# A change to a kernel

A Trainium2 kernel in raw Bass. Each change is traced through the code before it is run; then its result is given, and at the end why.

## The inputs

From the reference program:

~~~python
kernel_name = 'mk_dlrm_tower_d1_rec_r8_291c66'
~~~

The reference program's inputs, by name, type and shape:

~~~text
dense_ctx: float32 [512, 16]
ids: int32 [512, 39]
tbl_0: float32 [12500, 16]
tbl_1: float32 [12500, 16]
tbl_2: float32 [1000, 16]
tbl_3: float32 [1250, 16]
tbl_4: float32 [12500, 16]
tbl_5: float32 [125000, 16]
tbl_6: float32 [1000, 16]
tbl_7: float32 [1250, 16]
tbl_8: float32 [1250, 16]
tbl_9: float32 [1000, 16]
tbl_10: float32 [1250, 16]
tbl_11: float32 [1000, 16]
tbl_12: float32 [12500, 16]
tbl_13: float32 [12500, 16]
tbl_14: float32 [12500, 16]
tbl_15: float32 [1250, 16]
tbl_16: float32 [1000, 16]
tbl_17: float32 [12500, 16]
tbl_18: float32 [1000, 16]
tbl_19: float32 [125000, 16]
tbl_20: float32 [12500, 16]
tbl_21: float32 [1250, 16]
tbl_22: float32 [12500, 16]
tbl_23: float32 [125000, 16]
tbl_24: float32 [125000, 16]
tbl_25: float32 [1250, 16]
tbl_26: float32 [1000, 16]
tbl_27: float32 [1250, 16]
tbl_28: float32 [1000, 16]
tbl_29: float32 [1250, 16]
tbl_30: float32 [125000, 16]
tbl_31: float32 [1250, 16]
tbl_32: float32 [12500, 16]
tbl_33: float32 [125000, 16]
tbl_34: float32 [1000, 16]
tbl_35: float32 [1250, 16]
tbl_36: float32 [125000, 16]
tbl_37: float32 [12500, 16]
tbl_38: float32 [12500, 16]
W_top1: float32 [272, 512]
b_top1: float32 [512]
W_top2: float32 [512, 256]
b_top2: float32 [256]
W_top3: float32 [256, 1]
L0_rec_w0: float32 [39, 39, 128]
L0_rec_w1: float32 [39, 64, 128]
L0_rec_w2: float32 [39, 64, 128]
L0_rec_b0: float32 [128]
L0_rec_b1: float32 [128]
L0_rec_b2: float32 [128]
~~~

## The kernel

This version passes the check below.

~~~python
from contextlib import ExitStack
import numpy as np
import concourse.bass as bass
from concourse import mybir
P = 128
B = 512
F = 39
D = 16
S = 128
HALF = S // 2
DENSE = 16
H1, H2 = 512, 256
CB = 32
N = CB * D
NCH = B // CB
QUAD = 32
FPT = P // QUAD
GAT = -(-F // FPT)
LAST = (F - FPT * (GAT - 1)) * QUAD
GBUF = 3
DELTAS = (F + 1) // 2
DPT = P // F
T0 = -(-DELTAS // DPT)
R0 = DPT * F
R0_LAST = (DPT - (DPT * T0 - DELTAS)) * F
ROWS = F + FPT * (-(-(DELTAS - 1) // FPT))
G0 = -(-T0 // 2)
G1 = GAT
RING = 8
HRING = 4
EARLY = 6
LAST_EARLY = 4
RELU0_AFTER = (2, 2, 4)
PIECES = ((0, 3), (3, 6), (6, 10))
SPLIT = {"L0": (1,), "L2": (1, 3, 6, 8), "L1": (1, 3, 5, 7, 9)}
ON_DVE = {}
FIRST_GATHERS = {("L1", 1): 3, ("L1", 4): 3, ("L1", 7): 4}
GATHERS_AFTER = {("L0", 0): 2, ("L2", 1): 4, ("L1", 2): 2, ("L2", 6): 2}
ALU = mybir.AluOpType
ACT = mybir.ActivationFunctionType
AX = mybir.AxisListType
F32 = mybir.dt.float32
F32R = mybir.dt.float32r
I32 = mybir.dt.int32
def early_of(i):
    return LAST_EARLY if i == NCH - 1 else EARLY
def stages_of(i):
    out = []
    early = early_of(i)
    if i < NCH:
        out.append((i, "L0", range(G0)))
    if i >= 1:
        out.append((i - 1, "L2", range(early)))
    if i < NCH:
        out.append((i, "L1", range(G1)))
    if i >= 1:
        out.append((i - 1, "L2", range(early, G1)))
    return out
def finish_order(kind, gs):
    out = []
    for g in gs:
        if g not in SPLIT[kind]:
            out.append(g)
        if g - 1 in gs and g - 1 in SPLIT[kind]:
            out.append(g - 1)
    if gs[-1] in SPLIT[kind]:
        out.append(gs[-1])
    return out
STAGES = [x for i in range(NCH + 1) for x in stages_of(i)]
ORDER = [(c, kind, g) for c, kind, gs in STAGES for g in gs]
NUMBER = {x: n + 1 for n, x in enumerate(ORDER)}
DONE = {x: n + 1 for n, x in enumerate((c, kind, g) for c, kind, gs in STAGES for g in finish_order(kind, gs))}
SPLITS = [x for x in ORDER if x[2] in SPLIT[x[1]]]
SPLIT_NUMBER = {x: n + 1 for n, x in enumerate(SPLITS)}
POOL_NUMBER = {x: n + 1 for n, x in enumerate(x for x in SPLITS if x[1:] not in ON_DVE)}
DVE_NUMBER = {x: n + 1 for n, x in enumerate(x for x in SPLITS if x[1:] in ON_DVE)}
LOWS_AFTER = {}
for i in range(NCH + 1):
    for c, kind, gs in stages_of(i):
        for g in gs:
            if (c, kind, g) in DVE_NUMBER:
                at = NUMBER[c, kind, g] + ON_DVE[kind, g]
                if i >= NCH - 1:
                    at = min(at, NUMBER[c, kind, gs[-1]])
                LOWS_AFTER.setdefault(at, []).append((c, kind, g))
def slot(c, kind, g):
    return (NUMBER[c, kind, g] - 1) % RING
def split_slot(c, kind, g):
    return (SPLIT_NUMBER[c, kind, g] - 1) % HRING
def shape_of(kind, g):
    if kind == "L0":
        return (R0_LAST, 1) if g == G0 - 1 else (R0, 2)
    return (LAST, 2) if g == G1 - 1 else (P, 2)
def whole(kind):
    return [g for g in range(G1) if g not in SPLIT[kind]]
def gathers_after(i, kind, g):
    return FIRST_GATHERS.get((kind, g), 0) if i == 0 else GATHERS_AFTER.get((kind, g), 0)
def stage_end(c, kind):
    return max(DONE[c, kind, g] for g in range(G0 if kind == "L0" else G1))
def tower_kernel(nc, ids, offsets, table, w0a, w0b, w1, w1_split, w2, w2_split, biases, wt1, bt1, wt2, bt2, wt3, ctxT, out):
    with ExitStack() as ctx:
        def sb(name, shape, dt=F32):
            return ctx.enter_context(nc.sbuf_tensor(name, shape, dt))
        def psum(name, shape, dt=F32):
            return ctx.enter_context(nc.psum_tensor(name, shape, dt))
        def sem(name):
            return ctx.enter_context(nc.semaphore(name))
        ids_sb = sb("ids_sb", [P, NCH, GAT], I32)
        offsets_sb = sb("offsets_sb", [P, GAT], I32)
        index = sb("index", [P, NCH, GAT], I32)
        gat = sb("gat", [P, GBUF, GAT, D])
        x0_dram = nc.dram_tensor("x0_rows", [NCH, ROWS, N], F32, kind="Internal")
        x0base = sb("x0base", [R0, N])
        spread0 = sb("spread0", [P, T0, N])
        spread = sb("spread", [P, 2, G1, N])
        w0_sb = sb("w0_sb", [R0, T0, S])
        w1_sb = sb("w1_sb", [P, 2 * len(whole("L1")), S])
        w2_sb = sb("w2_sb", [P, 2 * len(whole("L2")), S])
        high_w = {k: sb(f"high_w_{k}", [P, 2 * len(SPLIT[k]), S], F32R) for k in SPLIT}
        low_w = {k: sb(f"low_w_{k}", [P, 2 * len(SPLIT[k]), S], F32R) for k in SPLIT}
        wide1, wide2 = 2 * len(SPLIT["L1"]) * S, 2 * len(SPLIT["L2"]) * S
        n1, n2 = -(-wide1 // N), -(-wide2 // N)
        w1_part = spread[:, 1, 0:n1, :].rearrange("p g n -> p (g n)")[:, 0:wide1]
        w2_part = spread[:, 1, n1:n1 + n2, :].rearrange("p g n -> p (g n)")[:, 0:wide2]
        bias_sb = sb("bias_sb", [S, 3])
        prod = sb("prod", [P, RING, 2, N])
        w0_mirror = prod[0:R0, 0, :, :].rearrange("p k n -> p (k n)")[:, 0:T0 * S]
        high = sb("high", [P, HRING, 2, N], F32R)
        low = sb("low", [P, HRING, 2, N], F32R)
        r01 = sb("r01", [P, N])
        r2 = sb("r2", [P, N])
        logit01 = sb("logit01", [P, B])
        logit2 = sb("logit2", [P, B])
        ctx_sb = sb("ctx_sb", [DENSE, B])
        wt1_sb = sb("wt1_sb", [P, 2, H1])
        wt1c_sb = sb("wt1c_sb", [DENSE, H1])
        bt1_sb = sb("bt1_sb", [P, H1 // P])
        wt2_sb = sb("wt2_sb", [P, H1 // P, H2])
        bt2_sb = sb("bt2_sb", [P, H2 // P])
        wt3_sb = sb("wt3_sb", [P, H2 // P])
        y_sb = sb("y_sb", [1, B])
        h1 = spread0[:, 0:H1 // P, :]
        h2 = spread0[:, H1 // P:H1 // P + H2 // P, :]
        base = psum("base", [P, N])
        x1 = psum("x1", [P, 2, N])
        x2 = psum("x2", [P, 2, N])
        z0 = psum("z0", [P, N])
        z1 = psum("z1", [P, N])
        z2 = psum("z2", [P, N])
        h1_sum = (z0, x1[:, 0, :], x1[:, 1, :], base)
        h2_sum = (z1, x2[:, 0, :])
        ids_in = sem("ids_in")
        index_ready = sem("index_ready")
        w0_in = sem("w0_in")
        w1_in = sem("w1_in")
        w2_in = sem("w2_in")
        bias_in = sem("bias_in")
        top_in = sem("top_in")
        gathered = [sem(f"gathered{b}") for b in range(GBUF)]
        x0_stored = [sem(f"x0_stored{b}") for b in range(2)]
        base_in = sem("base_in")
        base_ready = sem("base_ready")
        spread0_first = sem("spread0_first")
        spread0_in = sem("spread0_in")
        spread_in = [[sem(f"spread_in{p}_{b}") for b in range(2)] for p in range(len(PIECES))]
        w0_folded = sem("w0_folded")
        high_w_ready = sem("high_w_ready")
        low_w_ready = sem("low_w_ready")
        prod_done = sem("prod_done")
        high_ready = sem("high_ready")
        pool_low = sem("pool_low")
        dve_low = sem("dve_low")
        mm_done = sem("mm_done")
        x1_ready = sem("x1_ready")
        x2_ready = sem("x2_ready")
        r0_ready = sem("r0_ready")
        r1_ready = sem("r1_ready")
        r2_ready = sem("r2_ready")
        summed01 = sem("summed01")
        summed2 = sem("summed2")
        h1_done = sem("h1_done")
        h1_ready = sem("h1_ready")
        h2_done = sem("h2_done")
        h2_ready = sem("h2_ready")
        y_done = sem("y_done")
        y_ready = sem("y_ready")
        out_written = sem("out_written")
        block = ctx.enter_context(nc.Block())
        @block.sync
        def _(sp):
            def store_x0(c):
                sp.wait_ge(gathered[c % GBUF], 16 * GAT * (c // GBUF + 1))
                done = x0_stored[c % 2]
                first = x0_dram[c, 0:1, 0:1]
                full = GAT - 1
                sp.dma_start(bass.AP(first.tensor, first.offset, [[D, P], [FPT * N, full], [1, D]]),
                             gat[:, c % GBUF, 0:full, :]).then_inc(done, 16)
                tail = x0_dram[c, FPT * full:FPT * full + 1, 0:1]
                sp.dma_start(bass.AP(tail.tensor, tail.offset, [[D, LAST], [1, D]]),
                             gat[0:LAST, c % GBUF, full, :]).then_inc(done, 16)
                again = x0_dram[c, F:F + 1, 0:1]
                many = (ROWS - F) // FPT
                sp.dma_start(bass.AP(again.tensor, again.offset, [[D, P], [FPT * N, many], [1, D]]),
                             gat[:, c % GBUF, 0:many, :]).then_inc(done, 16)
            def load_base(c):
                sp.wait_ge(x0_stored[c % 2], 48 * (c // 2 + 1))
                if c >= 1:
                    sp.wait_ge(base_ready, c)
                row = x0_dram[c, 0:1, 0:1]
                for j in range(DPT):
                    sp.dma_start(x0base[j * F:(j + 1) * F, :], bass.AP(row.tensor, row.offset, [[N, F], [1, N]])
                                 ).then_inc(base_in, 16)
            def load_spread0(c, at, end, done):
                if c >= 1:
                    sp.wait_ge(prod_done, NUMBER[c - 1, "L0", G0 - 1])
                for j in range(DPT):
                    many = min(end, DELTAS - j * T0) - at
                    row = x0_dram[c, j * T0 + at:j * T0 + at + 1, 0:1]
                    src = bass.AP(row.tensor, row.offset, [[N, F], [1, many * N]])
                    sp.dma_start(spread0[j * F:(j + 1) * F, at:at + many, :].rearrange("p t n -> p (t n)"), src
                                 ).then_inc(done, 16)
            def load_spread(c, p):
                at, end = PIECES[p]
                if c == 1 and p == 0:
                    sp.wait_ge(low_w_ready, 3)
                if c >= 2:
                    sp.wait_ge(prod_done, NUMBER[c - 2, "L2", end - 1])
                for q in range(FPT):
                    many = min(end, F - q * G1) - at
                    row = x0_dram[c, q * G1 + at:q * G1 + at + 1, 0:1]
                    src = bass.AP(row.tensor, row.offset, [[0, QUAD], [1, many * N]])
                    sp.dma_start(spread[q * QUAD:(q + 1) * QUAD, c % 2, at:at + many, :].rearrange("p g n -> p (g n)"),
                                 src).then_inc(spread_in[p][c % 2], 16)
            sp.dma_start(ids_sb[:, :, :], ids).then_inc(ids_in, 16)
            sp.dma_start(offsets_sb[:, :], offsets).then_inc(ids_in, 16)
            sp.dma_start(w0_sb[:, :, :], w0a).then_inc(w0_in, 16)
            sp.dma_start(w0_mirror, w0b).then_inc(w0_in, 16)
            sp.dma_start(bias_sb[:, :], biases).then_inc(bias_in, 16)
            sp.dma_start(w1_part, w1_split).then_inc(w1_in, 16)
            sp.dma_start(w2_part, w2_split).then_inc(w2_in, 16)
            sp.dma_start(w1_sb[:, :, :], w1).then_inc(w1_in, 16)
            sp.dma_start(w2_sb[:, :, :], w2).then_inc(w2_in, 16)
            store_x0(0)
            load_base(0)
            load_spread0(0, 0, 2, spread0_first)
            load_spread0(0, 2, T0, spread0_in)
            for p in range(len(PIECES)):
                load_spread(0, p)
            store_x0(1)
            load_base(1)
            load_spread0(1, 0, T0, spread0_in)
            for p in range(len(PIECES)):
                load_spread(1, p)
            sp.dma_start(wt1_sb[:, :, :], wt1[0:2 * P, :].rearrange("(t p) n -> p t n", p=P)).then_inc(top_in, 16)
            sp.dma_start(wt1c_sb[:, :], wt1[2 * P:, :]).then_inc(top_in, 16)
            sp.dma_start(bt1_sb[:, :], bt1).then_inc(top_in, 16)
            sp.dma_start(wt2_sb[:, :, :], wt2.rearrange("(t p) n -> p t n", p=P)).then_inc(top_in, 16)
            sp.dma_start(bt2_sb[:, :], bt2).then_inc(top_in, 16)
            sp.dma_start(wt3_sb[:, :], wt3).then_inc(top_in, 16)
            sp.dma_start(ctx_sb[:, :], ctxT).then_inc(top_in, 16)
            store_x0(2)
            for i in range(1, NCH - 1):
                load_base(i + 1)
                load_spread0(i + 1, 0, T0, spread0_in)
                for p in range(len(PIECES)):
                    load_spread(i + 1, p)
                if i + 2 < NCH:
                    store_x0(i + 2)
            sp.wait_ge(y_ready, 1)
            sp.dma_start(out.rearrange("b o -> o b"), y_sb[:, :]).then_inc(out_written, 16)
            sp.wait_ge(out_written, 16)
        @block.gpsimd
        def _(pool):
            def gather(c, j):
                if j == 0 and c >= GBUF:
                    old = c - GBUF
                    pool.wait_ge(x0_stored[old % 2], 48 * (old // 2 + 1))
                rows = LAST if j == GAT - 1 else P
                pool.indirect_dma_start(
                    out=gat[0:rows, c % GBUF, j, :], out_offset=None, in_=table,
                    in_offset=bass.IndirectOffsetOnAxis(ap=index[0:rows, c, j:j + 1], axis=0),
                ).then_inc(gathered[c % GBUF], 16)
            def take_low(c, kind, g):
                pool.wait_ge(high_ready, SPLIT_NUMBER[c, kind, g])
                rows, k = shape_of(kind, g)
                h = split_slot(c, kind, g)
                pool.tensor_tensor(low[0:rows, h, 0:k, :], prod[0:rows, slot(c, kind, g), 0:k, :],
                                   high[0:rows, h, 0:k, :].bitcast(F32), ALU.subtract).then_inc(pool_low, 1)
            pool.wait_ge(ids_in, 32)
            pool.tensor_tensor(index[:, :, :], ids_sb[:, :, :],
                               offsets_sb[:, :].unsqueeze(1).to_broadcast([P, NCH, GAT]), ALU.add
                               ).then_inc(index_ready, 1)
            pool.wait_ge(index_ready, 1)
            for c in range(2):
                for j in range(GAT):
                    gather(c, j)
            for i in range(NCH + 1):
                ahead = [(i + 2, j) for j in range(GAT)] if i + 2 < NCH else []
                for c, kind, gs in stages_of(i):
                    for g in gs:
                        if (c, kind, g) in POOL_NUMBER:
                            take_low(c, kind, g)
                        for _ in range(gathers_after(i, kind, g)):
                            if ahead:
                                gather(*ahead.pop(0))
                assert not ahead
        @block.scalar
        def _(act):
            def split_weights(kind, rows, w):
                act.activation(high_w[kind][0:rows, :, :].rearrange("p t s -> p (t s)"), w, ACT.Copy
                               ).then_inc(high_w_ready, 1)
            def take_base(c):
                act.wait_ge(base_in, 16 * DPT * (c + 1))
                if c >= 1:
                    act.wait_ge(prod_done, NUMBER[c - 1, "L0", G0 - 1])
                act.activation(base[0:R0, :], x0base[:, :], ACT.Copy).then_inc(base_ready, 1)
            def take_high(c, kind, g):
                n = SPLIT_NUMBER[c, kind, g]
                act.wait_ge(prod_done, NUMBER[c, kind, g])
                if n > HRING:
                    act.wait_ge(mm_done, DONE[SPLITS[n - 1 - HRING]])
                rows, k = shape_of(kind, g)
                act.activation(high[0:rows, split_slot(c, kind, g), 0:k, :],
                               prod[0:rows, slot(c, kind, g), 0:k, :], ACT.Copy).then_inc(high_ready, 1)
            def copies(to, z, layer, tile, ready):
                if tile == 0:
                    parts = [(0, HALF, 0), (HALF, S, 0)]
                else:
                    parts = [(q * QUAD, (q + 1) * QUAD, (q + 1) % 2 * QUAD) for q in range(FPT)]
                for at, end, k in parts:
                    act.activation(to[at:end, tile, :], z[k:k + end - at, :], ACT.Relu,
                                   bias=bias_sb[k:k + end - at, layer:layer + 1]).then_inc(ready, 1)
            def relu0(c, part):
                if part == 0:
                    act.wait_ge(mm_done, stage_end(c, "L0"))
                    if c >= 1:
                        act.wait_ge(prod_done, NUMBER[c - 1, "L1", G1 - 1])
                if part < 2:
                    copies(x1, z0, 0, part, x1_ready)
                    return
                if c >= 1:
                    act.wait_ge(summed01, c)
                act.activation(r01[0:HALF, :], z0[HALF:S, :], ACT.Relu,
                               bias=bias_sb[HALF:S, 0:1]).then_inc(r0_ready, 1)
            def relu1(c, part):
                if part == 0:
                    act.wait_ge(mm_done, stage_end(c, "L1"))
                    if c >= 1:
                        act.wait_ge(prod_done, NUMBER[c - 1, "L2", G1 - 1])
                if part < 2:
                    copies(x2, z1, 1, part, x2_ready)
                    return
                act.activation(r01[HALF:S, :], z1[HALF:S, :], ACT.Relu,
                               bias=bias_sb[HALF:S, 1:2]).then_inc(r1_ready, 1)
            def relu2(c):
                act.wait_ge(mm_done, stage_end(c, "L2"))
                if c >= 1:
                    act.wait_ge(summed2, c)
                act.activation(r2[:, :], z2[:, :], ACT.Relu, bias=bias_sb[:, 2:3]).then_inc(r2_ready, 1)
            act.wait_ge(w0_folded, 1)
            split_weights("L0", R0, w0_sb[:, 2 * SPLIT["L0"][0]:2 * SPLIT["L0"][0] + 2, :].rearrange("p t s -> p (t s)"))
            act.wait_ge(w1_in, 32)
            split_weights("L1", P, w1_part)
            act.wait_ge(w2_in, 32)
            split_weights("L2", P, w2_part)
            act.wait_ge(bias_in, 16)
            take_base(0)
            for i in range(NCH + 1):
                if i >= 1:
                    for part in range(3):
                        relu1(i - 1, part)
                if i == NCH:
                    relu2(NCH - 2)
                for c, kind, gs in stages_of(i):
                    for g in gs:
                        if (c, kind, g) in SPLIT_NUMBER:
                            take_high(c, kind, g)
                        if kind == "L0" and g == G0 - 1 and i >= 2:
                            relu2(i - 2)
                        if kind == "L2" and i < NCH:
                            for part in range(3):
                                if g == RELU0_AFTER[part]:
                                    relu0(i, part)
                        if kind == "L1" and g == 3 and i + 1 < NCH:
                            take_base(i + 1)
                    if kind == "L0" and i == 0:
                        for part in range(3):
                            relu0(i, part)
            relu2(NCH - 1)
            act.wait_ge(top_in, 16 * 7)
            for m in range(H1 // P):
                act.wait_ge(h1_done, m + 1)
                act.activation(h1[:, m, :], h1_sum[m][:, :], ACT.Relu,
                               bias=bt1_sb[:, m:m + 1]).then_inc(h1_ready, 1)
            for m in range(H2 // P):
                act.wait_ge(h2_done, m + 1)
                act.activation(h2[:, m, :], h2_sum[m][:, :], ACT.Relu,
                               bias=bt2_sb[:, m:m + 1]).then_inc(h2_ready, 1)
            act.wait_ge(y_done, 1)
            act.activation(y_sb[:, :], z0[0:1, :], ACT.Copy).then_inc(y_ready, 1)
        @block.vector
        def _(dve):
            def free_slot(c, kind, g):
                n = NUMBER[c, kind, g] - RING
                if n < 1:
                    return
                old = ORDER[n - 1]
                if old in DVE_NUMBER:
                    dve.wait_ge(dve_low, DVE_NUMBER[old])
                elif old in POOL_NUMBER:
                    dve.wait_ge(pool_low, POOL_NUMBER[old])
                else:
                    dve.wait_ge(mm_done, DONE[old])
            def product0(c, g):
                if g == 0:
                    dve.wait_ge(base_ready, c + 1)
                    if c == 0:
                        dve.wait_ge(spread0_first, 16 * DPT)
                    else:
                        dve.wait_ge(spread0_in, 16 * DPT * (c + 1))
                if c == 0 and g == 1:
                    dve.wait_ge(spread0_in, 16 * DPT)
                free_slot(c, "L0", g)
                rows, k = shape_of("L0", g)
                dve.tensor_tensor(prod[0:rows, slot(c, "L0", g), 0:k, :], spread0[0:rows, 2 * g:2 * g + k, :],
                                  base[0:rows, :].unsqueeze(1).to_broadcast([rows, k, N]),
                                  ALU.mult).then_inc(prod_done, 1)
            def product(c, kind, g):
                x, ready = (x1, x1_ready) if kind == "L1" else (x2, x2_ready)
                if g == 0:
                    dve.wait_ge(ready, (2 + FPT) * (c + 1))
                for p, (at, _) in enumerate(PIECES):
                    if g == at and kind == "L1":
                        dve.wait_ge(spread_in[p][c % 2], 16 * FPT * (c // 2 + 1))
                free_slot(c, kind, g)
                rows, k = shape_of(kind, g)
                dve.tensor_tensor(prod[0:rows, slot(c, kind, g), :, :],
                                  spread[0:rows, c % 2, g, :].unsqueeze(1).to_broadcast([rows, k, N]),
                                  x[0:rows, :, :], ALU.mult).then_inc(prod_done, 1)
            def sum01(c):
                dve.wait_ge(r0_ready, c + 1)
                dve.wait_ge(r1_ready, c + 1)
                dve.tensor_reduce(logit01[:, c * CB:(c + 1) * CB], r01[:, :].rearrange("p (b d) -> p b d", d=D),
                                  AX.X, ALU.add).then_inc(summed01, 1)
            def sum2(c):
                dve.wait_ge(r2_ready, c + 1)
                dve.tensor_reduce(logit2[:, c * CB:(c + 1) * CB], r2[:, :].rearrange("p (b d) -> p b d", d=D),
                                  AX.X, ALU.add).then_inc(summed2, 1)
            def take_low(c, kind, g):
                dve.wait_ge(high_ready, SPLIT_NUMBER[c, kind, g])
                rows, k = shape_of(kind, g)
                h = split_slot(c, kind, g)
                dve.tensor_tensor(low[0:rows, h, 0:k, :], prod[0:rows, slot(c, kind, g), 0:k, :],
                                  high[0:rows, h, 0:k, :].bitcast(F32), ALU.subtract).then_inc(dve_low, 1)
            def split_weights(kind, rows, w, done):
                dve.wait_ge(high_w_ready, done)
                dve.tensor_tensor(low_w[kind][0:rows, :, :].rearrange("p t s -> p (t s)"), w,
                                  high_w[kind][0:rows, :, :].rearrange("p t s -> p (t s)").bitcast(F32),
                                  ALU.subtract).then_inc(low_w_ready, 1)
            dve.wait_ge(w0_in, 32)
            w0_all = w0_sb[:, :, :].rearrange("p t s -> p (t s)")
            dve.tensor_tensor(w0_all, w0_all, w0_mirror, ALU.add).then_inc(w0_folded, 1)
            split_weights("L0", R0, w0_sb[:, 2 * SPLIT["L0"][0]:2 * SPLIT["L0"][0] + 2, :].rearrange("p t s -> p (t s)"), 1)
            split_weights("L1", P, w1_part, 2)
            split_weights("L2", P, w2_part, 3)
            for i in range(NCH + 1):
                for c, kind, gs in stages_of(i):
                    for g in gs:
                        if kind == "L0":
                            product0(c, g)
                        else:
                            product(c, kind, g)
                        for x in LOWS_AFTER.get(NUMBER[c, kind, g], ()):
                            take_low(*x)
                        if kind == "L2" and g == 1:
                            sum01(c)
                        if kind == "L2" and g == 3 and c >= 1:
                            sum2(c - 1)
            sum2(NCH - 1)
        @block.tensor
        def _(pe):
            def sum_whole(c, kind, g, closes):
                z, w = {"L0": (z0, w0_sb), "L1": (z1, w1_sb), "L2": (z2, w2_sb)}[kind]
                at = 2 * g if kind == "L0" else 2 * whole(kind).index(g)
                rows, k = shape_of(kind, g)
                pe.wait_ge(prod_done, NUMBER[c, kind, g])
                for j in range(k):
                    last = pe.matmul(z[:, :], w[0:rows, at + j, :], prod[0:rows, slot(c, kind, g), j, :],
                                     start=g == 0 and j == 0, stop=closes and j == k - 1)
                last.then_inc(mm_done, 1)
            def sum_high(c, kind, g):
                z = {"L0": z0, "L1": z1, "L2": z2}[kind]
                at = 2 * SPLIT[kind].index(g)
                rows, k = shape_of(kind, g)
                h = split_slot(c, kind, g)
                pe.wait_ge(high_ready, SPLIT_NUMBER[c, kind, g])
                for j in range(k):
                    for v in (high_w, low_w):
                        pe.matmul(z[:, :], v[kind][0:rows, at + j, :], high[0:rows, h, j, :],
                                  start=g == 0 and j == 0 and v is high_w, stop=False)
            def sum_low(c, kind, g, closes):
                z = {"L0": z0, "L1": z1, "L2": z2}[kind]
                at = 2 * SPLIT[kind].index(g)
                rows, k = shape_of(kind, g)
                h = split_slot(c, kind, g)
                if (c, kind, g) in POOL_NUMBER:
                    pe.wait_ge(pool_low, POOL_NUMBER[c, kind, g])
                else:
                    pe.wait_ge(dve_low, DVE_NUMBER[c, kind, g])
                for j in range(k):
                    last = pe.matmul(z[:, :], high_w[kind][0:rows, at + j, :], low[0:rows, h, j, :],
                                     start=False, stop=closes and j == k - 1)
                last.then_inc(mm_done, 1)
            def sum_stage(c, kind, gs):
                closing = stage_end(c, kind)
                if gs[0] == 0 and c >= 1:
                    pe.wait_ge({"L0": r0_ready, "L1": r1_ready, "L2": r2_ready}[kind], c)
                for g in gs:
                    if g in SPLIT[kind]:
                        sum_high(c, kind, g)
                    else:
                        sum_whole(c, kind, g, DONE[c, kind, g] == closing)
                    if g - 1 in gs and g - 1 in SPLIT[kind]:
                        sum_low(c, kind, g - 1, DONE[c, kind, g - 1] == closing)
                if gs[-1] in SPLIT[kind]:
                    sum_low(c, kind, gs[-1], DONE[c, kind, gs[-1]] == closing)
            pe.wait_ge(w1_in, 32)
            pe.wait_ge(w2_in, 32)
            pe.wait_ge(low_w_ready, 3)
            for i in range(NCH):
                for c, kind, gs in stages_of(i):
                    sum_stage(c, kind, gs)
            pe.wait_ge(top_in, 16 * 7)
            pe.wait_ge(r0_ready, NCH)
            for m in range(H1 // P):
                pe.matmul(h1_sum[m][:, :], wt1c_sb[:, m * P:(m + 1) * P], ctx_sb[:, :], start=True, stop=False)
            for c, kind, gs in stages_of(NCH):
                sum_stage(c, kind, gs)
            pe.wait_ge(summed01, NCH)
            for m in range(H1 // P):
                pe.matmul(h1_sum[m][:, :], wt1_sb[:, 0, m * P:(m + 1) * P], logit01[:, :], start=False, stop=False)
            pe.wait_ge(summed2, NCH)
            for m in range(H1 // P):
                pe.matmul(h1_sum[m][:, :], wt1_sb[:, 1, m * P:(m + 1) * P], logit2[:, :],
                          start=False, stop=True).then_inc(h1_done, 1)
            for m in range(H2 // P):
                for k in range(H1 // P):
                    if m == 0:
                        pe.wait_ge(h1_ready, k + 1)
                    last = pe.matmul(h2_sum[m][:, :], wt2_sb[:, k, m * P:(m + 1) * P], h1[:, k, :],
                                     start=(k == 0), stop=(k == H1 // P - 1))
                last.then_inc(h2_done, 1)
            for k in range(H2 // P):
                pe.wait_ge(h2_ready, k + 1)
                last = pe.matmul(z0[0:1, :], wt3_sb[:, k:k + 1], h2[:, k, :],
                                 start=(k == 0), stop=(k == H2 // P - 1))
            last.then_inc(y_done, 1)
def layer_rows(w, gs):
    full = np.zeros((FPT * G1, 2, QUAD, S), w.dtype)
    full[:F] = w.reshape(F, 2, QUAD, S)
    full = full.reshape(FPT, G1, 2, QUAD, S)
    rows = np.stack([np.stack([full[q, :, (q + tile) % 2] for q in range(FPT)]) for tile in range(2)])
    return rows.transpose(1, 3, 2, 0, 4)[:, :, list(gs)].reshape(P, 2 * len(gs) * S)
def first_rows(w, second, first):
    full = np.zeros((T0 * DPT, F, S), w.dtype)
    full[:DELTAS] = w[first, second]
    return full.reshape(DPT, T0, F, S).transpose(0, 2, 1, 3).reshape(R0, T0 * S)
def kernel(**inputs):
    import concourse.bacc as bacc
    from concourse.bass_utils import run_bass_kernel_spmd
    a = {k: np.asarray(v) for k, v in inputs.items()}
    fields = np.arange(F)
    h_of = np.tile(fields, (DELTAS, 1))
    k_of = np.stack([(fields + d) % F for d in range(DELTAS)])
    w0 = a["L0_rec_w0"]
    w0b = first_rows(w0, h_of, k_of).reshape(DPT, F, T0, S).copy()
    w0b[0, :, 0, :] = 0
    starts = np.cumsum([0] + [a[f"tbl_{f}"].shape[0] for f in range(F)])[:F]
    ids = np.zeros((NCH, CB, GAT * FPT), np.int32)
    ids[:, :, :F] = a["ids"].reshape(NCH, CB, F)
    offsets = np.zeros(GAT * FPT, np.int32)
    offsets[:F] = starts
    arrays = {
        "ids": ids.reshape(NCH, CB, GAT, FPT).transpose(3, 1, 0, 2).reshape(P, NCH * GAT),
        "offsets": np.repeat(offsets.reshape(GAT, FPT).T, QUAD, axis=0),
        "table": np.concatenate([a[f"tbl_{f}"] for f in range(F)], axis=0),
        "w0a": first_rows(w0, k_of, h_of),
        "w0b": w0b.reshape(R0, T0 * S),
        "w1": layer_rows(a["L0_rec_w1"], whole("L1")),
        "w1_split": layer_rows(a["L0_rec_w1"], SPLIT["L1"]),
        "w2": layer_rows(a["L0_rec_w2"], whole("L2")),
        "w2_split": layer_rows(a["L0_rec_w2"], SPLIT["L2"]),
        "biases": np.stack([a["L0_rec_b0"], a["L0_rec_b1"], a["L0_rec_b2"]], axis=1),
        "wt1": a["W_top1"],
        "bt1": a["b_top1"].reshape(-1, P).T,
        "wt2": a["W_top2"],
        "bt2": a["b_top2"].reshape(-1, P).T,
        "wt3": a["W_top3"].reshape(-1, P).T,
        "ctxT": a["dense_ctx"].T,
    }
    arrays = {f"{k}_dram": np.ascontiguousarray(v) for k, v in arrays.items()}
    nc = bacc.Bacc("TRN2", target_bir_lowering=False, num_devices=1)
    ap = {k: nc.dram_tensor(k, v.shape, mybir.dt.from_np(v.dtype), kind="ExternalInput").ap()
          for k, v in arrays.items()}
    out = nc.dram_tensor("out_dram", (B, 1), F32, kind="ExternalOutput").ap()
    tower_kernel(nc, *[ap[f"{k}_dram"] for k in ("ids", "offsets", "table", "w0a", "w0b", "w1", "w1_split", "w2",
                                                 "w2_split", "biases",
                                                 "wt1", "bt1", "wt2", "bt2", "wt3", "ctxT")], out)
    r = run_bass_kernel_spmd(nc, [arrays], core_ids=[0])
    return r.results[0]["out_dram"]
~~~

## The check

Each version is built for the chip and then run in the instruction-level simulator with its race detector on. The run must end, and the outputs must be finite and agree with the reference within bounds. A version can fail by a data race, a semaphore race, a deadlock, NaN or inf, wrong values, a read of memory that it has not written, or a refusal by the build. The simulator fills memory that was never written with NaN and refuses most reads of bytes that still belong to an earlier tile.

## Change 1, to the kernel above

~~~diff
--- before.py
+++ after.py
@@ -34,7 +34,8 @@
 PIECES = ((0, 3), (3, 6), (6, 10))
 SPLIT = {"L0": (1,), "L2": (1, 3, 6, 8), "L1": (1, 3, 5, 7, 9)}
 ON_DVE = {}
-FIRST_GATHERS = {("L1", 1): 3, ("L1", 4): 3, ("L1", 7): 4}
+FIRST_GATHERS = {("L0", 1): 7, ("L1", 9): 3}
+FIRST_CUTS = ((0, 2), (2, 4), (4, T0))
 GATHERS_AFTER = {("L0", 0): 2, ("L2", 1): 4, ("L1", 2): 2, ("L2", 6): 2}
 ALU = mybir.AluOpType
 ACT = mybir.ActivationFunctionType
@@ -160,7 +161,7 @@
         x0_stored = [sem(f"x0_stored{b}") for b in range(2)]
         base_in = sem("base_in")
         base_ready = sem("base_ready")
-        spread0_first = sem("spread0_first")
+        spread0_first = [sem(f"spread0_first{n}") for n in range(len(FIRST_CUTS))]
         spread0_in = sem("spread0_in")
         spread_in = [[sem(f"spread_in{p}_{b}") for b in range(2)] for p in range(len(PIECES))]
         w0_folded = sem("w0_folded")
@@ -202,30 +203,30 @@
                 many = (ROWS - F) // FPT
                 sp.dma_start(bass.AP(again.tensor, again.offset, [[D, P], [FPT * N, many], [1, D]]),
                              gat[:, c % GBUF, 0:many, :]).then_inc(done, 16)
-            def load_base(c):
+            def load_base(c, js=range(DPT)):
                 sp.wait_ge(x0_stored[c % 2], 48 * (c // 2 + 1))
                 if c >= 1:
                     sp.wait_ge(base_ready, c)
                 row = x0_dram[c, 0:1, 0:1]
-                for j in range(DPT):
+                for j in js:
                     sp.dma_start(x0base[j * F:(j + 1) * F, :], bass.AP(row.tensor, row.offset, [[N, F], [1, N]])
                                  ).then_inc(base_in, 16)
-            def load_spread0(c, at, end, done):
+            def load_spread0(c, at, end, done, js=range(DPT)):
                 if c >= 1:
                     sp.wait_ge(prod_done, NUMBER[c - 1, "L0", G0 - 1])
-                for j in range(DPT):
+                for j in js:
                     many = min(end, DELTAS - j * T0) - at
                     row = x0_dram[c, j * T0 + at:j * T0 + at + 1, 0:1]
                     src = bass.AP(row.tensor, row.offset, [[N, F], [1, many * N]])
                     sp.dma_start(spread0[j * F:(j + 1) * F, at:at + many, :].rearrange("p t n -> p (t n)"), src
                                  ).then_inc(done, 16)
-            def load_spread(c, p):
+            def load_spread(c, p, qs=range(FPT)):
                 at, end = PIECES[p]
                 if c == 1 and p == 0:
                     sp.wait_ge(low_w_ready, 3)
                 if c >= 2:
                     sp.wait_ge(prod_done, NUMBER[c - 2, "L2", end - 1])
-                for q in range(FPT):
+                for q in qs:
                     many = min(end, F - q * G1) - at
                     row = x0_dram[c, q * G1 + at:q * G1 + at + 1, 0:1]
                     src = bass.AP(row.tensor, row.offset, [[0, QUAD], [1, many * N]])
@@ -241,11 +242,11 @@
             sp.dma_start(w1_sb[:, :, :], w1).then_inc(w1_in, 16)
             sp.dma_start(w2_sb[:, :, :], w2).then_inc(w2_in, 16)
             store_x0(0)
-            load_base(0)
-            load_spread0(0, 0, 2, spread0_first)
-            load_spread0(0, 2, T0, spread0_in)
+            load_base(0, (0, 1))
+            for n, (at, end) in enumerate(FIRST_CUTS):
+                load_spread0(0, at, end, spread0_first[n], (0, 1))
             for p in range(len(PIECES)):
-                load_spread(0, p)
+                load_spread(0, p, (0, 1))
             store_x0(1)
             load_base(1)
             load_spread0(1, 0, T0, spread0_in)
@@ -309,6 +310,26 @@
             def split_weights(kind, rows, w):
                 act.activation(high_w[kind][0:rows, :, :].rearrange("p t s -> p (t s)"), w, ACT.Copy
                                ).then_inc(high_w_ready, 1)
+            def load_first():
+                act.wait_ge(x0_stored[0], 48)
+                j = DPT - 1
+                row = x0_dram[0, 0:1, 0:1]
+                act.dma_start(x0base[j * F:(j + 1) * F, :], bass.AP(row.tensor, row.offset, [[N, F], [1, N]])
+                              ).then_inc(base_in, 16)
+                for n, (at, end) in enumerate(FIRST_CUTS):
+                    many = min(end, DELTAS - j * T0) - at
+                    row = x0_dram[0, j * T0 + at:j * T0 + at + 1, 0:1]
+                    src = bass.AP(row.tensor, row.offset, [[N, F], [1, many * N]])
+                    act.dma_start(spread0[j * F:(j + 1) * F, at:at + many, :].rearrange("p t n -> p (t n)"), src
+                                  ).then_inc(spread0_first[n], 16)
+            def load_first_spread():
+                for p, (at, end) in enumerate(PIECES):
+                    for q in (2, 3):
+                        many = min(end, F - q * G1) - at
+                        row = x0_dram[0, q * G1 + at:q * G1 + at + 1, 0:1]
+                        src = bass.AP(row.tensor, row.offset, [[0, QUAD], [1, many * N]])
+                        act.dma_start(spread[q * QUAD:(q + 1) * QUAD, 0, at:at + many, :].rearrange("p g n -> p (g n)"),
+                                      src).then_inc(spread_in[p][0], 16)
             def take_base(c):
                 act.wait_ge(base_in, 16 * DPT * (c + 1))
                 if c >= 1:
@@ -335,6 +356,8 @@
                     act.wait_ge(mm_done, stage_end(c, "L0"))
                     if c >= 1:
                         act.wait_ge(prod_done, NUMBER[c - 1, "L1", G1 - 1])
+                if c == 0 and part == 1:
+                    return
                 if part < 2:
                     copies(x1, z0, 0, part, x1_ready)
                     return
@@ -364,9 +387,11 @@
             act.wait_ge(w2_in, 32)
             split_weights("L2", P, w2_part)
             act.wait_ge(bias_in, 16)
+            load_first()
             take_base(0)
+            load_first_spread()
             for i in range(NCH + 1):
-                if i >= 1:
+                if i >= 2:
                     for part in range(3):
                         relu1(i - 1, part)
                 if i == NCH:
@@ -375,6 +400,9 @@
                     for g in gs:
                         if (c, kind, g) in SPLIT_NUMBER:
                             take_high(c, kind, g)
+                        if i == 1 and kind == "L0" and g == 1:
+                            for part in range(3):
+                                relu1(0, part)
                         if kind == "L0" and g == G0 - 1 and i >= 2:
                             relu2(i - 2)
                         if kind == "L2" and i < NCH:
@@ -414,12 +442,11 @@
             def product0(c, g):
                 if g == 0:
                     dve.wait_ge(base_ready, c + 1)
-                    if c == 0:
-                        dve.wait_ge(spread0_first, 16 * DPT)
-                    else:
-                        dve.wait_ge(spread0_in, 16 * DPT * (c + 1))
-                if c == 0 and g == 1:
-                    dve.wait_ge(spread0_in, 16 * DPT)
+                    if c >= 1:
+                        dve.wait_ge(spread0_in, 16 * DPT * c)
+                for n, (at, _) in enumerate(FIRST_CUTS):
+                    if c == 0 and 2 * g == at:
+                        dve.wait_ge(spread0_first[n], 16 * DPT)
                 free_slot(c, "L0", g)
                 rows, k = shape_of("L0", g)
                 dve.tensor_tensor(prod[0:rows, slot(c, "L0", g), 0:k, :], spread0[0:rows, 2 * g:2 * g + k, :],
@@ -437,6 +464,13 @@
                 dve.tensor_tensor(prod[0:rows, slot(c, kind, g), :, :],
                                   spread[0:rows, c % 2, g, :].unsqueeze(1).to_broadcast([rows, k, N]),
                                   x[0:rows, :, :], ALU.mult).then_inc(prod_done, 1)
+            def first_copies():
+                dve.wait_ge(bias_in, 16)
+                dve.wait_ge(mm_done, stage_end(0, "L0"))
+                for q in range(FPT):
+                    k = (q + 1) % 2 * QUAD
+                    dve.tensor_scalar(x1[q * QUAD:(q + 1) * QUAD, 1, :], z0[k:k + QUAD, :],
+                                      bias_sb[k:k + QUAD, 0:1], 0.0, ALU.add, ALU.max).then_inc(x1_ready, 1)
             def sum01(c):
                 dve.wait_ge(r0_ready, c + 1)
                 dve.wait_ge(r1_ready, c + 1)
@@ -476,6 +510,8 @@
                             sum01(c)
                         if kind == "L2" and g == 3 and c >= 1:
                             sum2(c - 1)
+                    if i == 0 and kind == "L0":
+                        first_copies()
             sum2(NCH - 1)
         @block.tensor
         def _(pe):
~~~

### Trace

1. The diff, in order.
 - Constants: `FIRST_GATHERS` becomes 7 after ("L0",1) and 3 after ("L1",9). `FIRST_CUTS` = ((0,2),(2,4),(4,7)) is new.
 - `spread0_first` becomes three semaphores.
 - `load_base`, `load_spread0` and `load_spread` gain `js`/`qs`. For chunk 0, sync issues only j=0,1 and q=0,1.
 - Scalar gains `load_first` (j=2 of `x0base`, `spread0`) and `load_first_spread` (q=2,3 of `spread`, buffer 0), touching `base_in`, `spread0_first[n]` and `spread_in[p][0]`.
 - `relu0` skips part 1 for c=0. `relu1(0)` moves after `take_high(1,"L0",1)`.
 - `product0` has new waits.
 - Vector gains `first_copies`, reading bank `z0` and `bias_sb`, writing bank `x1[:,1]`, and incrementing `x1_ready`.

2. Constants: N=512, NCH=16, GAT=G1=10, DELTAS=20, DPT=3, T0=7, R0=117, G0=4. Gathers at i=0: 7+3=10, equal to GAT, so `assert not ahead` holds. They fill `gat[:,2]` for chunk 2, a fresh buffer. `store_x0(2)` still waits for `gathered[2]` at 160. Both keys occur in the i=0 stages. Closed.

3. Can `base_in` be met by other increments? Chunk 0 gives 32 from sync and 16 from scalar, and `take_base(0)` waits for 48. The next increments come from `load_base(1)`, behind `sp.wait_ge(base_ready, c)` with c=1, which `take_base(0)` raises. So 48 means all three landed. `load_first` waits for `x0_stored[0]` at 48; the next increments on that semaphore are in `store_x0(2)`, later on sync than `load_base(1)`, hence behind the same `base_ready`. Closed.

4. Coverage of `spread0`. Scalar's j=2 has `many = min(end, 6) - at`, that is 2, 2, 2, into rows 78..116, t=0..5. Sync's j=0,1 give t=0..6 on rows 0..77. Vector g=0,1,2 has 2g=0,2,4 and waits for each cut at 48 = 32+16. Then g=3 reads t=6 on `R0_LAST`=78 rows, inside cut 2 already waited for. For c=1, `spread0_in` is now 0 before its load and the wait is `16 * DPT * c` = 48; for c=15 it is 720 against 15 loads of 48. Each later load waits for the previous chunk's last L0 `prod_done`. The counts agree.

5. Coverage of `spread` buffer 0. Per piece, sync adds 32 and scalar 32, and `product(0,"L1",at)` waits for 64. For q=3, `F - 30` = 9, so piece 2 loads g=6..8, and g=9 uses `LAST`=96 rows. The weight staging `w1_part` and `w2_part` lies in buffer 1. Chunk 2's reload waits for `prod_done` of chunk 0's L2, after vector's waits on all pieces. Scalar issues these loads after `load_first` passed `x0_stored[0]`. The DMA queues of both engines are legal issuers of plain copies. Closed.

6. Does moving `relu1(0)` close a cycle? L0 of chunk 0 is numbers 1..4, L1 is 5..14, and L0 of chunk 1 is 15..18. Vector's slot waits for 15..18 concern numbers 7..10, all L1 of chunk 0. `take_high(1,"L0",1)` is split 7 and waits for `prod_done` 16 and for the end of split 3, (0,"L1",3). Tensor reaches that without `x2`. `relu1(0)` then waits for `mm_done` 14, and vector needs `x2_ready` only at L2 of chunk 0, after number 18. `sum01(0)` finds `r1_ready` 1. Tensor's L1 of chunk 1 needs `r1_ready` 1 and comes later. No cycle.

7. Is the new vector instruction legal? `dve.tensor_scalar(x1[q*QUAD:..., 1, :], z0[k:k + QUAD, :], bias_sb[k:k + QUAD, 0:1], 0.0, ALU.add, ALU.max)` has one PSUM tensor input, one [32,1] SBUF scalar and a 4-byte PSUM output. Starts are 0, 32, 64 and 96 for the output and 32, 0, 32, 0 for the input. `k` equals the `(q + 1) % 2 * QUAD` of `copies` for tile 1, and add then max with 0 is Relu with bias. `bias_in` is waited for. Values agree.

8. Is `x1_ready` sound? Scalar part 0 gives 2, vector gives 4, and `product(0,"L1",0)` waits for 6. Scalar's next increments wait for `prod_done` of number 14. Can tensor overwrite `z0` before vector's reads end? Tensor's first L0 matmul of chunk 1 waits for `prod_done` 15, which vector raises only after its own wait for `x1_ready` 6. Closed.

9. Which engines use bank `z0` between `mm_done` 4 and `x1_ready` 6? Scalar: `act.wait_ge(mm_done, stage_end(c, "L0"))`, then part 0 reads `z0[0:64]` twice, quadrants 0 and 1. Vector: `dve.wait_ge(mm_done, stage_end(0, "L0"))`, then it reads `z0[32:64]`, `z0[0:32]` and the same pair again. Both waits are for 4, and no semaphore passes between the two engines before the reads. Scalar at that point has finished `take_high(0,"L0",1)`, on which `mm_done` 4 itself depends; vector has issued its fourth product, on which it depends too. So both are released by the same increment and run 512-column reads together.

10. Are two reads harmless? As bytes, yes. As bank accesses, no: the Trainium skill's PSUM page says any two engines on one bank and 32-partition quadrant at once collide, ScalarE read with VectorE read included, with wrong data for the readers. Scalar's 0:64 read spans both quadrants that vector reads, so the quadrant exception gives nothing. The destinations `x1[:, 0]` and `x1[:, 1]` are separate 2 KiB banks and do not collide. Scalar's part 2 reads quadrants 2 and 3 of `z0`, disjoint from vector's.

11. Was such sharing present before? Previously all readers of `z0` in the layer stages were scalar instructions, on one in-order queue, and vector never read `z0`. The overlap is new. Whether the simulator's detector tests two reads of a bank is not settled by the printed lines; the check does list a PSUM bank conflict.

12. Weighing. DMA counts, semaphore totals, slots and reordering all close. The one fault is the unordered scalar and vector access to bank `z0`, quadrants 0 and 1, released by one `mm_done` value. No deadlock or value error precedes it. The forecast is a PSUM bank conflict in chunk 0, with doubt only over whether read against read is reported.

Verdict before the run: it fails with a data race (chance of passing: 47 in 100).

### Result

The version failed with a data race.

~~~text
PsumBankConflict: PSUM bank conflict (core 0): Activation READ(z0) and the earlier DVE READ(z0) both use PSUM bank 5, partitions 0-31, and nothing orders them: the earlier instruction is DVE instruction #12 and engine Activation is only synchronized with DVE instructions through #8.
Prior Instruction I-2251 : DVE TensorScalarPtr out=[dt.float32@x1_set+98816:[[1024, 32], [1, 512]]] in=[dt.float32@z0_set:[[512, 32], [1, 512]], dt.float32@bias_sb_set:[[3, 32], [1, 1]], 0] op0=AluOpType.add reverse0=False op1=AluOpType.max reverse1=False apply_transpose=False is_tensor_scalar_addr=False is_scalar_tensor_tensor=False is_tensor_tensor_scan=False negate_second_output=False  update:S[x1_ready]++1
Current Instruction I-1351 : ACT Activation wait:S[mm_done]>=4 out=[dt.float32@x1_set:[[1024, 64], [1, 512]]] in=[dt.float32@z0_set:[[512, 64], [1, 512]], dt.float32@bias_sb_set:[[3, 64], [1, 1]], 1, 0] func=ActivationFunctionType.Relu  update:S[x1_ready]++1
~~~

## Trying a fix

Step 9 found it. DVE #12 is `first_copies` with q=3 (98816 = 96*1024 + 512); #8 is the fourth product. Both read `z0` partitions 0-31. Vector must wait for scalar's two part-0 copies, `x1_ready` 2; part 2 uses other quadrants.

~~~diff
--- before.py
+++ after.py
@@ -468,4 +468,5 @@
                 dve.wait_ge(bias_in, 16)
                 dve.wait_ge(mm_done, stage_end(0, "L0"))
+                dve.wait_ge(x1_ready, 2)
                 for q in range(FPT):
                     k = (q + 1) % 2 * QUAD
~~~

Only scalar's part 0 can raise `x1_ready` to 2; vector's four increments follow the wait, and scalar's next need `prod_done` 14. Part 0 needs `mm_done` 4 and nothing from `first_copies`, so no cycle arises, and the total stays 6. Part 2 still overlaps vector, in quadrants 2 and 3 against 0 and 1; the message reports by quadrant. A fault hidden behind the first one is the remaining risk, and a modest one. Chance of passing: 90 in 100.

The patched version passed the check.

The run confirms that ordering vector's copies after scalar's part 0 clears the conflict, and that the check accepts part 2 beside vector in other quadrants; the patched version was not run on a chip. The two instructions that the message names as reading `z0` partitions 0-31 are DVE #12 and scalar's first part-0 copy; DVE #8, the fourth product, reads `spread0` and `base`. "Vector must wait" is too strong: an order the other way would also do. The patch cures the fault and keeps `first_copies`. It gives up the overlap of vector's copies with scalar's two part-0 copies.

## Why change 1 failed

The rule comes from the Trainium skill's PSUM page: two engines on one bank and 32-partition quadrant need an order, reads against reads included. Before the change scalar made all the `copies` from `z0` itself, so its in-order queue protected these lines. A shared wait for the matmul does not replace that order.

On a chip the failing version would probably be wrong too: that page reports the pairing as raising `PSUM_COLLISION`. Both reads are released by one increment, so overlap is likely.

The trace in hindsight. The forecast was right. Steps 9 and 10 decided it. The result settles the doubt in step 11 about whether the detector reports two reads of a bank: it does. The pass of the patched version also supports, for the simulator, the DMA splitting, the new `product0` waits, the gather schedule and the moved `relu1(0)` of steps 2 to 6, and the instruction and values of step 7, all of which it keeps.

Step 11 is false where it says that the check lists a PSUM bank conflict: the printed check names data races, semaphore races, deadlocks, NaN or inf, wrong values, unwritten reads and build refusals, and the conflict was reported as a data race.

To carry over. When a change lets a second engine read or write a PSUM bank, check that semaphores order the two engines wherever they share a bank and 32-partition quadrant, even if both only read and both wait for the same matmul.
